# A change to a kernel

A Trainium2 kernel in raw Bass for eight cores. Each change is traced through the code before it is run; then its result is given, and at the end why.

## The inputs

From the reference program:

~~~python
kernel_name = 'mk_vit_tower_cls_d1_tok_img1024_r4_9a590f'
~~~

The reference program's inputs, by name, type and shape, before any split over the cores:

~~~text
x: float32 [16, 512, 256, 4]
cls_tok: float32 [1, 1, 256]
L0_tok_weight: float32 [256, 4]
L0_tok_weighted_sum: float32 [256, 256]
L0_attn_W_kv_down: float32 [256, 128]
L0_attn_W_k_up: float32 [128, 256]
L0_attn_W_v_up: float32 [128, 256]
L0_attn_W_q: float32 [256, 256]
L0_attn_W_q_rope: float32 [256, 32]
L0_attn_W_k_rope: float32 [128, 32]
L0_attn_W_o: float32 [256, 256]
L0_ffn_w_up: float32 [1024, 256]
L0_ffn_w_down: float32 [256, 1024]
~~~

## The kernel

This version passes the check below. Parts that the changes do not touch are left out, as marked.

~~~python
from contextlib import ExitStack
import concourse.bass as bass
from concourse import mybir
F32 = mybir.dt.float32
F32R = mybir.dt.float32r
BF16 = mybir.dt.bfloat16
ALU = mybir.AluOpType
ACT = mybir.ActivationFunctionType
AX_X = mybir.AxisListType.X
P = 128
LN_EPS = 1e-5
RMS_EPS = 1e-8
MASKED = -1e30
def constant_layout(head_count, tokens):
    widths = {"identity": P, "ones": P, "head_of": 2 * head_count, "causal": P, "fold": 64, "select": 2,
              "powers": 8, "rope": tokens}
    at, first = {}, 0
# ... lines 18 to 21 left out
def vit_tower_kernel(nc, x, cls_tok, tok_sum, tok_weight, w_kv_down, w_k_up, w_v_up, w_q,
                     w_q_rope, w_k_rope, w_o, w_ffn_up, w_ffn_down, constants, out):
    B, _, PAIRS, KT, PT = x.shape
    T = PAIRS * PT
# ... lines 26 to 29 left out
    FF = w_ffn_up.shape[1]
    H = 16
# ... lines 32 to 34 left out
    GT = FF // P
# ... lines 36 to 38 left out
    HT = H // FT
# ... lines 40 to 46 left out
    RING = 2
# ... lines 48 to 52 left out
    GU = GT // 2
# ... lines 54 to 58 left out
    PT_AT = {0: (0, 0), 1: (1, 0), 3: (1, 3 * P), 2: (2, 0)}
# ... lines 60 to 63 left out
    P_RING = GH + 1
    ctx = ExitStack()
    with ctx:
# ... lines 67 to 70 left out
        bank = [ctx.enter_context(nc.psum_tensor(f"bank{n}", [P, 512], F32)) for n in range(8)]
        const = sb("const", [P, n_const])
        def table(name):
            first, width = at[name]
            return const[:, first:first + width]
        ident = table("identity")
        ones = table("ones")
# ... lines 78 to 102 left out
        h = sb("h", [P, B, TT, D])
# ... lines 104 to 114 left out
        prod = sb("prod", [P, T])
# ... lines 116 to 121 left out
        probs_room = sb("probs_room", [P, P_RING * PW + below_width])
        probs_T = probs_room[:, 0:P_RING * PW].rearrange("p (s n) -> p s n", n=PW)
        oT = sb("oT", [P, NG, T])
        g_first = P_RING * PW - 2 * RING * T
        g_sq = probs_room[:, g_first:g_first + RING * T].rearrange("p (s n) -> p s n", n=T)
        g_sb = probs_room[:, g_first + RING * T:g_first + 2 * RING * T].rearrange("p (s n) -> p s n", n=T)
        late_x = probs_room[:, KT * D:KT * D + XU * T].rearrange("p (u j n) -> p u j n", u=XU, j=2)
# ... lines 129 to 135 stand in the diff
        moments_next = sb("moments_next", [P, TT, 2])
        col = sb("col", [P, 2, TT])
        base = sb("base", [P, 2, TT])
        root = sb("root", [P, 2, TT])
        base_next = sb("base_next", [P, 1, TT])
        root_next = sb("root_next", [P, 1, TT])
        neg_s0 = sb("neg_s0", [P, 2, TT, H])
# ... lines 143 to 152 left out
        assert FT * FF == GT * D == XU * T
# ... lines 154 to 168 left out
        cls_base, cls_root, base_ffn, root_ffn, col_ffn = (
# ... lines 170 to 199 left out
        filled = [sem(f"bank{n}_filled") for n in range(8)]
        drained = [sem(f"bank{n}_drained") for n in range(8)]
# ... lines 202 to 218 left out
        s_g_sum = sem("g_squares_summed")
        s_g_sq = sem("g_squares_ready")
        s_down = sem("down_used")
        s_out = sem("out_rows_ready")
        s_base = sem("power_base_ready")
# ... lines 224 to 248 left out
        parts = [
            {"front": 0, "schedule": SCHEDULE_0},
            {"attend": 0, "front": 1, "schedule": slots_of(f=F_SLOTS, n=N_SLOTS, u=U_SLOTS[0])},
            {"attend": 1, "back": 0, "schedule": slots_of(u=U_SLOTS[1], b=B_SLOTS[0], B=B_SLOTS[1])},
# ... lines 253 to 255 left out
        for which, chunks in (("f", F_CHUNKS), ("n", F_CHUNKS), ("b", B_CHUNKS), ("B", B_CHUNKS),
# ... lines 257 to 260 left out
        EARLY = PAIRS * XU - 1
        na = [sum("attend" in q for q in parts[:k]) for k in range(len(parts) + 1)]
        nf = [sum("front" in q for q in parts[:k]) for k in range(len(parts) + 1)]
        bank_of, fill_of, read_of, before = {}, {}, {}, {}
        fills, reads = [0] * 8, [0] * 8
        def place(unit, n, own_fill=True):
            bank_of[unit], before[unit] = n, reads[n]
# ... lines 268 to 274 stand in the diff
            turn[banks] += 1
        beside_attention = [False]
        def place_filler(unit):
            place_in_turn(unit, FILLERS if beside_attention[0] else ANY)
        def place_half(unit, p):
            if beside_attention[0]:
                place_in_turn(unit, FILLERS)
            else:
                place(unit, 6 + p)
# ... lines 284 to 295 left out
        def place_back(k, p):
            for i in (2 * p, 2 * p + 1):
                place_filler(("oTok", k, i))
# ... lines 299 to 301 left out
            place_filler(("fT1", k, p))
            count_up("features", "fT1", k, p)
            yield
            place_filler(("y", k, p))
# ... lines 306 to 308 left out
                count_up("rows", "normed", k, i)
            yield
            place_filler(("fT2", k, p))
            count_up("features", "fT2", k, p)
            yield
        def place_ffn(image):
            for m in range(G_CHUNKS):
# ... lines 316 to 327 stand in the diff
            for n in range(PAIRS * XU + 1):
                if n and (n - 1) % XU == 0:
                    place_half(("h", k, (n - 1) // XU), (n - 1) // XU)
                yield
            place_filler(("fT0", k, 0))
            count_up("features", "fT0", k, 0)
            yield
            yield
            place_filler(("fT0", k, 1))
            count_up("features", "fT0", k, 1)
            yield
            for unit in (("c", k), ("q", k, 0), ("rot", k), ("k", k, 0), ("rope", k), ("q", k, 1),
                         ("k", k, 1)):
                place_filler(unit)
                yield
            place_filler(("s0", k))
            for _ in range(S0_PIECES):
                yield
            for p in range(PAIRS):
                place_filler(("v", k, p))
# ... lines 348 to 384 left out
        def steps_of(k):
            first = H * attended.index(k)
# ... lines 387 to 408 left out
        for k, part in enumerate(parts):
# ... lines 410 to 412 left out
            if "attend" in part:
                for g in range(NG):
                    place(("o", k, g), 7, own_fill=False)
# ... lines 416 to 422 left out
        def full(*unit):
            return filled[bank_of[unit]], fill_of[unit]
        def read(*unit):
            return drained[bank_of[unit]], read_of[unit]
        def of(*unit):
            return bank[bank_of[unit]]
        def weight_part(n):
            return slice(n * n_w // W_CHUNKS, (n + 1) * n_w // W_CHUNKS)
        def ternary_part(n):
            return slice(n * TERNARY_WIDTH, (n + 1) * TERNARY_WIDTH)
        def tokens_done(k, u):
            p, n = divmod(u, XU)
            if n == XU - 1:
                return full("h", k, p)
            return s_tok_used, (PAIRS * nf[k] + p) * (XU - 1) + n + 1
        def down_done(u):
            (image, p), n = divmod(u // GU, PAIRS), u % GU
            if n == GU - 1:
# ... lines 441 to 450 stand in the diff
                       "e": ffn(1), "w": weights(), "c": cls(), "u": ternary(), "t": cls_row()}
            for k, part in enumerate(parts):
                def slots(part=part, k=k):
                    for slot in range(3 * len(steps_of(k))):
                        for which in part["schedule"][slot]:
                            next(fillers[which])
                        yield
# ... lines 458 to 465 left out
        def ring_of(k):
            return 2 * RING if k == 0 else RING
        def xT(half, k, u):
            n = u % ring_of(k)
            return xT_halves[half][:, n, :] if n < RING else (q_stack, k_stack)[half][:, GH + n, :]
# ... lines 471 to 480 left out
        with nc.Block() as block:
            @block.sync
            def _(sp):
# ... lines 484 to 497 left out
                def load_stack(image, j):
                    t, first = divmod(2 * j, HT)
                    slot = 2 * (j % GH)
                    for w, stack in ((0, q_stack), (1, k_stack)):
                        rows = scratch[image, w, t].rearrange("r p n -> (r p) n") \
                            .rearrange("(rows j) n -> rows j n", j=HT)
                        sp.dma_start(stack[0:CONTENT, slot:slot + 2, :].bitcast(F32),
                                     rows[:, first:first + 2, :]).then_inc(s_stack[j % GH], 16)
# ... lines 506 to 518 left out
                def project(k, image, t):
                    for w, name in ((0, "q"), (1, "k")):
                        sp.wait_ge(*read(name, k, t))
# ... lines 522 to 544 left out
                def next_pair(k, j):
                    last = j - GH if j >= GH else j + H // 2 - GH
                    sp.wait_ge(*full("sT", k, 2 * last + 1, 2))
# ... lines 548 to 554 left out
                sp.wait_ge(*read("rope", 0))
# ... lines 556 to 578 left out
                sp.wait_ge(*read("rope", 1))
# ... lines 580 to 602 left out
                sp.wait_ge(s_stored, 16 * B + 16 * PAIRS * B)
                for t in range(FT):
                    sp.wait_ge(s_scratch[t], 16 * 4 * B)
            @block.gpsimd
            def _(pool):
                nc.gpsimd.memset(warm[:, :], 0.0).then_inc(s_warm, 1)
                pool.wait_ge(s_tok_in, 32)
                for d in range(DIN // 2, DIN):
                    nc.gpsimd.tensor_tensor(tok_prod[:, FT * d:FT * (d + 1), :], sum_T,
                                            weight_all[:, d:d + 1, :].broadcast_to([P, FT, D]),
                                            ALU.mult).then_inc(s_tok_prod[1], 1)
                def raise_base(base, root, rows, cols, *norm):
                    pool.wait_ge(s_base, raises[norm])
                    nc.gpsimd.tensor_tensor(root[0:rows, :, cols], base[0:rows, :, cols],
                                            powers[0:rows, :, cols], ALU.pow).then_inc(s_root, 1)
                def attend(k, image, slot):
                    for step in steps_of(k):
                        at = step - LAG - 1
                        if head_at(at):
                            for u in range(1, 3):
                                pool.wait_ge(*read("sT", *head_at(at), u))
                            for tiles in DIAGONAL:
                                first, last = (512 * PT_AT[j][0] + PT_AT[j][1] for j in tiles)
                                pair = probs_T[:, at % P_RING, first:2 * last - first].rearrange(
# ... lines 627 to 652 left out
                def cls():
# ... lines 654 to 661 left out
                    pool.wait_ge(*full("cls", 3))
# ... lines 663 to 687 left out
                def front(k, image):
                    for n in range(F_CHUNKS):
                        if n in (PAIRS * XU - 2, PAIRS * XU + 1):
                            p = int(n > PAIRS * XU)
                            cols = slice(2 * p, 2 * p + 2)
# ... lines 693 to 699 left out
                def back(k, image, p):
                    pool.wait_ge(s_p0, na[k])
                    pool.wait_ge(s_ternary, WEIGHTS * TERNARY_STEPS)
                    for i in (2 * p, 2 * p + 1):
                        nc.gpsimd.tensor_tensor(
# ... lines 705 to 707 left out
                            ALU.mult).then_inc(s_p0v0, 1)
                        yield
                    yield
                    raise_base(base, root, P, slice(2 * p, 2 * p + 2), "norm", k, p)
                    yield
                    yield
                    yield
                def ffn(image):
                    for m in range(G_CHUNKS):
# ... lines 717 to 734 stand in the diff
            def _(act):
                def copy(dst, src):
                    return nc.scalar.activation(dst, src, ACT.Copy)
                def load(dst, src, semaphore):
                    act.dma_start(dst, src).then_inc(semaphore, 16)
                def load_rope(j):
# ... lines 741 to 745 left out
                def attend(k, image, slot):
                    for step in steps_of(k):
                        head = head_at(step - LAG)
                        def exponentials(u):
# ... lines 750 to 752 left out
                            act.wait_ge(*full("sT", *head, u))
                            nc.scalar.activation(
                                probs_T[:, at % P_RING, 512 * u:512 * u + n], of("sT", *head, u)[:, 0:n], ACT.Exp,
                                scale=SCALE).then_inc(drained[bank_of[("sT", *head, u)]], 1)
# ... lines 757 to 759 left out
                        if pair_at(step):
                            m = (step - 3) // 2
                            if m >= 2:
                                act.wait_ge(*full("sT", *head_at(2 * m - 3), 2))
                            unit = ("m", *pair_at(step))
                            act.wait_ge(*full(*unit))
                            copy(q_cross[parts[unit[1]]["attend"]][2 * DR:CROSS, m % 2, :],
                                 of(*unit)[2 * DR:CROSS, :]
                                 ).then_inc(drained[bank_of[unit]], 1)
# ... lines 769 to 778 left out
                        if head_at(at) and at % GH == GH - 1:
                            now, hd = head_at(at)
                            act.wait_ge(s_pv, (at + 1) // GH)
                            if hd == GH - 1 and "back" in parts[now]:
                                for i in range(TT):
                                    act.wait_ge(*full("oTok", now, i))
                            copy(oT[:, hd // GH, :], bank[7][:, :]).then_inc(drained[7], 1)
# ... lines 786 to 809 left out
                def features_hi(k, stage, p, halves=(fT_hi, fT_lo)):
                    act.wait_ge(*full(stage, k, p))
                    copy(halves[0][:, :, p * PT:(p + 1) * PT],
                         of(stage, k, p)[:, :].rearrange("p (f n) -> p f n", f=FT)).then_inc(s_fT_hi, 1)
# ... lines 814 to 822 left out
                def ffn(image):
                    for m in range(G_CHUNKS):
                        if m < PAIRS * GU:
                            unit, u = ("g", image, *divmod(m, GU)), PAIRS * GU * image + m
                            act.wait_ge(*full(*unit))
                            if u >= RING:
                                act.wait_ge(s_g_split, u - RING + 1)
                            nc.scalar.activation(g_sb[:, m % RING, :], of(*unit)[:, :], ACT.Gelu
                                                 ).then_inc(drained[bank_of[unit]], 1)
                            act.wait_ge(*read(*unit))
                            if u >= RING:
                                act.wait_ge(*squares_summed(u - RING))
                            nc.scalar.activation(g_sq[:, m % RING, :], g_sb[:, m % RING, :], ACT.Square
                                                 ).then_inc(s_g_sq, 1)
                        yield
                def front(k, image):
                    def take_h(p):
                        act.wait_ge(*full("h", k, p))
                        copy(h[:, image, 2 * p:2 * p + 2, :].rearrange("p i n -> p (i n)"),
                             of("h", k, p)[:, :]).then_inc(drained[bank_of[("h", k, p)]], 1)
# ... lines 843 to 865 left out
                    act.wait_ge(*full("c", k))
                    copy(cT_hi, of("c", k)[:, :]).then_inc(s_half, 1)
# ... lines 868 to 871 left out
                    def half(name, w, t):
                        act.wait_ge(*full(name, k, t))
                        copy(qk[:, w, 0, t, :], of(name, k, t)[:, :]).then_inc(s_half, 1)
# ... lines 875 to 883 left out
                    act.wait_ge(*full("rope", k))
                    copy(rope[:, 0, :], of("rope", k)[0:2 * DR, :]).then_inc(s_half, 1)
# ... lines 886 to 890 left out
                    if k == 0:
                        act.wait_ge(*read("rope", 0))
# ... lines 893 to 898 left out
                    for u in range(PAIRS):
                        act.wait_ge(*full("v", k, u))
# ... lines 901 to 905 left out
                        last.then_inc(drained[bank_of[("v", k, u)]], 1)
# ... lines 907 to 909 left out
            def _(dve):
# ... lines 911 to 918 left out
                for d in range(DIN // 2):
                    nc.vector.tensor_tensor(tok_prod[:, FT * d:FT * (d + 1), :], sum_T,
                                            weight_all[:, d:d + 1, :].broadcast_to([P, FT, D]),
                                            ALU.mult).then_inc(s_tok_prod[0], 1)
# ... lines 923 to 932 left out
                def features_lo(k, stage, p, halves=(fT_hi, fT_lo)):
                    dve.wait_ge(s_fT_hi, counts[("features", stage, k, p)])
                    cols = slice(p * PT, (p + 1) * PT)
                    low(halves[1][:, :, cols], of(stage, k, p)[:, :].rearrange("p (f n) -> p f n", f=FT),
                        halves[0][:, :, cols]).then_inc(drained[bank_of[(stage, k, p)]], 1)
# ... lines 938 to 942 left out
                def norm_row(src, dst, rms, *norm):
# ... lines 944 to 953 left out
                    nc.vector.tensor_scalar(dst, src, mean, scale if rms else rstd,
                                            ALU.subtract, ALU.mult).then_inc(s_cls, 1)
                def take(n, dst, src):
                    dve.wait_ge(*full("cls", n))
                    nc.vector.tensor_copy(dst, src).then_inc(drained[bank_of[("cls", n)]], 1)
# ... lines 959 to 970 left out
                def cls():
# ... lines 972 to 983 left out
                    dve.wait_ge(*full("cls", 2))
# ... lines 985 to 994 left out
                    nc.vector.tensor_copy(k0_rope[:, :], tiny[:, 13:14].broadcast_to([P, H])
                                          ).then_inc(drained[bank_of[("cls", 2)]], 1)
                    yield
                    dve.wait_ge(*full("cls", 3))
                    nc.vector.tensor_copy(v0_all[:, :], of("cls", 3)[:, 0:D])
                    nc.vector.tensor_tensor(row[0:1, 0, :], of("cls", 3)[0:1, 256:256 + D], row[0:1, 0, :],
                                            ALU.add).then_inc(drained[bank_of[("cls", 3)]], 1)
                    yield
                def ternary():
                    width = FT * FF // ABS_STEPS
                    for w in range(WEIGHTS):
# ... lines 1006 to 1014 left out
                        dve.wait_ge(*full("total", w))
                        nc.vector.reduce_sum(tiny[:, w:w + 1], of("total", w)[:, 0:ABS_STEPS], AX_X
                                             ).then_inc(drained[bank_of[("total", w)]], 1)
                        dve.wait_ge(*read("total", w))
                        link(nc.vector.tensor_scalar(tiny[:, 2 + w:3 + w], tiny[:, w:w + 1],
                                                     1.0 / (D * FF), 0.5, ALU.mult, ALU.mult))
                        nc.vector.tensor_scalar(tiny[:, 4 + w:5 + w], tiny[:, 2 + w:3 + w], -1.0, None,
                                                ALU.mult).then_inc(s_bounds, 1)
# ... lines 1023 to 1031 left out
                def cls_row():
                    dve.wait_ge(*read("cls", 3))
# ... lines 1034 to 1036 left out
                    dve.wait_ge(*read("cls", 4))
# ... lines 1038 to 1040 left out
                    dve.wait_ge(*full("cls", 5))
                    nc.vector.reduce_sum(tiny[:, 48:56], of("cls", 5)[:, 0:2 * GT].rearrange(
                        "p (g c) -> p g c", c=2), AX_X).then_inc(drained[bank_of[("cls", 5)]], 1)
                    dve.wait_ge(*read("cls", 5))
                    nc.vector.engine_nop().then_inc(s_cls, 1)
# ... lines 1046 to 1052 left out
                    dve.wait_ge(*full("cls", 6))
# ... lines 1054 to 1060 left out
                    nc.vector.reciprocal(tiny[0:1, 2:3], tiny[0:1, 1:2]
                                         ).then_inc(drained[bank_of[("cls", 6)]], 1)
                    yield
                    dve.wait_ge(*read("cls", 6))
                    dve.wait_ge(*full("cls", 7))
                    nc.vector.scalar_tensor_tensor(
                        out=row[0:1, 1, :], in0=of("cls", 7)[0:1, 0:D], scalar=tiny[0:1, 2:3],
                        in1=row[0:1, 0, :], op0=ALU.mult, op1=ALU.add
                        ).then_inc(drained[bank_of[("cls", 7)]], 1)
                    dve.wait_ge(*read("cls", 7))
                    nc.vector.engine_nop().then_inc(s_cls_row, 1)
# ... lines 1072 to 1076 left out
                def attend(k, image, slot):
                    if nf[k]:
                        dve.wait_ge(*read("s0", k - 1))
                    for step in steps_of(k):
                        hd = step % H
                        for u, tiles in enumerate(((2, 0), (3,))):
                            if head_at(step):
                                if u == 0 and hd % 2 == 0 and step >= 2:
                                    dve.wait_ge(s_shift, step // 2)
                                dve.wait_ge(*full("s", k, hd, u))
# ... lines 1087 to 1091 left out
                                last.then_inc(drained[bank_of[("s", k, hd, u)]], 1)
                            slot()
                        if head_at(step) and hd % 2:
                            both = slice(hd - 1, hd + 1)
                            dve.wait_ge(*full("s", k, hd, 2))
                            nc.vector.reduce_max(
                                row_max[:, :, 1:2], of("s", k, hd, 2)[:, :].rearrange("p (j n) -> p j n", j=2),
                                AX_X).then_inc(drained[bank_of[("s", k, hd, 2)]], 1)
                            for unit in ((hd - 1, 1), (hd, 0), (hd, 1), (hd, 2)):
                                dve.wait_ge(*read("s", k, *unit))
# ... lines 1102 to 1108 left out
                def back(k, image, p):
                    tiles = slice(2 * p, 2 * p + 2)
# ... lines 1111 to 1113 left out
                    for i in (2 * p, 2 * p + 1):
                        dve.wait_ge(*full("oTok", k, i))
# ... lines 1116 to 1120 left out
                        nc.vector.tensor_tensor(w, o[:, :, 0:HD], w, ALU.add
                                                ).then_inc(drained[bank_of[("oTok", k, i)]], 1)
                        dve.wait_ge(*read("oTok", k, i))
                        nc.vector.tensor_tensor(
                            rows[:, i, :].rearrange("p (n d) -> p n d", d=HD), w,
                            recip[:, i, :].unsqueeze(2).broadcast_to([P, H, HD]),
                            ALU.mult).then_inc(s_xn_b, 1)
# ... lines 1128 to 1130 left out
                    dve.wait_ge(*full("y", k, p))
                    sums = here[:, tiles, :].rearrange("p i n -> p (i n)")
                    nc.vector.tensor_tensor(sums, of("y", k, p)[:, :], sums, ALU.add
                                            ).then_inc(drained[bank_of[("y", k, p)]], 1)
                    dve.wait_ge(*read("y", k, p))
                    moments_of((2 * p, 2 * p + 1), here, stats, moments)
                    var = moments[:, tiles, 1]
                    nc.vector.tensor_scalar(base[:, 0, tiles], var, 1.0, LN_EPS, ALU.mult, ALU.add)
                    nc.vector.tensor_scalar(base[:, 1, tiles], var, 1.0, 0.0, ALU.mult, ALU.add
                                            ).then_inc(s_base, 1)
                    yield
                    rms, scale, rstd = col[:, 0, tiles], col[:, 1, tiles], root[:, 0, tiles]
                    dve.wait_ge(s_root, raises[("norm", k, p)])
                    link(nc.vector.tensor_tensor(rms, rstd, root[:, 1, tiles], ALU.mult))
                    link(nc.vector.tensor_scalar(rms, rms, RMS_EPS, None, ALU.add))
                    link(nc.vector.reciprocal(rms, rms))
                    link(nc.vector.tensor_tensor(scale, rstd, rms, ALU.mult))
                    for i in (2 * p, 2 * p + 1):
                        norm(rows, here, moments, col[:, 1, :], i).then_inc(s_xn_b, 1)
                    yield
                    features_lo(k, "fT2", p, ffn_in[image])
                    yield
                def ffn(image):
# ... lines 1154 to 1159 stand in the diff
                            u = PAIRS * GU * image + m
                            dve.wait_ge(*read("g", image, *divmod(m, GU)))
                            if u >= G_RING:
                                dve.wait_ge(*down_done(u - G_RING))
# ... lines 1164 to 1179 stand in the diff
                    rms, scale = col_ffn[:, 0, tiles], col_ffn[:, 1, tiles]
                    dve.wait_ge(s_root, raises[("ss", image, p)])
                    link(nc.vector.tensor_scalar(rms, root_ffn[:, 1, tiles], RMS_EPS, None, ALU.add))
                    link(nc.vector.reciprocal(scale, rms))
                    dve.wait_ge(*full("d", image, p))
                    for i in range(2):
                        last = nc.vector.scalar_tensor_tensor(
                            out=(xn, xn_next)[image][:, 2 * p + i, :],
                            in0=of("d", image, p)[:, i * D:i * D + D],
                            scalar=scale[:, i:i + 1], in1=h[:, image, 2 * p + i, :],
                            op0=ALU.mult, op1=ALU.add)
                    last.then_inc(drained[bank_of[("d", image, p)]], 1)
                    dve.wait_ge(*read("d", image, p))
                    nc.vector.engine_nop().then_inc(s_out, 1)
                def front(k, image):
                    done = PAIRS * XU * nf[k]
                    def moments_next_of(p):
                        tiles = slice(2 * p, 2 * p + 2)
                        dve.wait_ge(*read("h", k, p))
                        moments_of((2 * p, 2 * p + 1), h[:, image], stats_next, moments_next)
                        nc.vector.tensor_scalar(base_next[:, 0, tiles], moments_next[:, tiles, 1], 1.0,
                                                LN_EPS, ALU.mult, ALU.add).then_inc(s_base_next, 1)
# ... lines 1202 to 1228 left out
                    def half(unit, dst, src, hi):
                        halves[0] += 1
                        dve.wait_ge(s_half, halves[0])
                        low(dst, src, hi).then_inc(drained[bank_of[unit]], 1)
# ... lines 1233 to 1240 left out
                    dve.wait_ge(*full("rot", k))
                    nc.vector.tensor_tensor(prod[:, :], of("rot", k)[:, :], table("rope"),
                                            ALU.mult).then_inc(drained[bank_of[("rot", k)]], 1)
# ... lines 1244 to 1254 left out
                    dve.wait_ge(*full("s0", k))
# ... lines 1256 to 1258 left out
                    nc.vector.tensor_tensor(neg_s0[:, image, :, :], neg_s0[:, image, :, :], s0[:, :, 1, :],
                                            ALU.subtract).then_inc(drained[bank_of[("s0", k)]], 1)
# ... lines 1261 to 1265 left out
            def _(pe):
                fT = (fT_hi, fT_lo)
                cT = (cT_hi, cT_lo)
                def claim(*unit):
                    if before[unit] > 0:
                        pe.wait_ge(drained[bank_of[unit]], before[unit])
                    return bank[bank_of[unit]]
                def product(dst, pairs, lows=0, lows_ready=()):
                    for n, (lhsT, rhs) in enumerate(pairs):
                        if n == len(pairs) - lows:
                            for ready in lows_ready:
                                pe.wait_ge(*ready)
                        last = nc.tensor.matmul(dst, lhsT, rhs, start=n == 0, stop=n == len(pairs) - 1)
                    return last
                def fill(unit, dst, pairs, *lows):
                    product(dst, pairs, *lows).then_inc(filled[bank_of[unit]], 1)
# ... lines 1282 to 1286 left out
                def transpose_features(k, stage, p, rows, ready, count):
                    dst = claim(stage, k, p)
                    for j in range(2):
                        i = 2 * p + j
                        pe.wait_ge(ready, count(i))
                        for f in range(FT):
                            at_col = f * PT + j * P
                            last = nc.tensor.transpose(dst[:, at_col:at_col + P],
                                                       rows[:, i, f * P:f * P + P], ident)
                    last.then_inc(filled[bank_of[(stage, k, p)]], 1)
                def scores(k, hd, u):
# ... lines 1298 to 1306 left out
                    for n, (i, at_slot, c) in enumerate(products):
                        nc.tensor.matmul(dst[:, c:c + P * (i + 1)], q_stack[0:ROWS, at_slot, i * P:i * P + P],
                                         k_stack[0:ROWS, at_slot, 0:P * (i + 1)], start=n == 0, stop=False,
                                         skip_group_check=True)
# ... lines 1311 to 1317 left out
                    last.then_inc(filled[bank_of[("s", k, hd, u)]], 1)
                def shift_rows(k, m):
# ... lines 1320 to 1325 left out
                    last.then_inc(filled[bank_of[("m", k, m)]], 1)
                def transposed_scores(k, hd, u):
# ... lines 1328 to 1332 left out
                    if u == 0 and hd % 2 == 0:
                        pe.wait_ge(*read("m", k, hd // 2))
                    dst = claim("sT", k, hd, u)
                    tiles = [j for j in (0, 3, 1, 2) if PT_AT[j][0] == u]
                    for j in tiles:
                        c, n = PT_AT[j][1], T - j * P
                        keys = slice(j * P, j * P + P)
                        nc.tensor.matmul(dst[:, c:c + n], k_stack[0:ROWS, slot, keys],
                                         q_stack[0:ROWS, slot, j * P:T],
                                         start=j == tiles[0], stop=False,
                                         skip_group_check=True)
# ... lines 1344 to 1346 left out
                    last.then_inc(filled[bank_of[("sT", k, hd, u)]], 1)
# ... lines 1348 to 1360 left out
                def attend(k, image, slot):
                    for step in steps_of(k):
# ... lines 1363 to 1374 left out
                        if last_head and last_head[1] % GH == GH - 1:
                            part, hd = last_head
                            if hd == GH - 1:
                                for u in range(2):
                                    pe.wait_ge(*read("v", part - 1, u))
# ... lines 1380 to 1389 left out
                def row_to_columns(n, ready):
# ... lines 1391 to 1394 left out
                    last.then_inc(filled[bank_of[("cls", n)]], 1)
# ... lines 1396 to 1398 left out
                def cls():
# ... lines 1400 to 1404 left out
                    pe.wait_ge(*read("cls", 0))
# ... lines 1406 to 1411 left out
                    pe.wait_ge(*read("cls", 1))
# ... lines 1413 to 1421 left out
                    pe.wait_ge(*read("cls", 2))
# ... lines 1423 to 1436 left out
                def cls_row():
# ... lines 1438 to 1446 left out
                    last.then_inc(filled[bank_of[("cls", 5)]], 1)
# ... lines 1448 to 1455 left out
                    last.then_inc(filled[bank_of[("cls", 6)]], 1)
                    yield
                    pe.wait_ge(*read("cls", 6))
# ... lines 1459 to 1461 left out
                    last.then_inc(filled[bank_of[("cls", 7)]], 1)
                    yield
                def back(k, image, p):
                    rows = (xn, xn_next)[image]
                    pe.wait_ge(*read("o", k - 1, NG - 1))
                    for i in (2 * p, 2 * p + 1):
# ... lines 1468 to 1471 left out
                        last.then_inc(filled[bank_of[("oTok", k, i)]], 1)
# ... lines 1473 to 1484 left out
                    last.then_inc(filled[bank_of[("y", k, p)]], 1)
# ... lines 1486 to 1490 left out
                def ffn(image):
                    halves = ffn_in[image]
                    def up(p, n):
                        if n == 0:
                            pe.wait_ge(s_fT_hi, counts[("features", "fT2", 2 + image, p)])
                        dst = claim("g", image, p, n)
                        for j in range(2):
                            ft = 2 * n + j
                            last = product(dst[:, j * PT:j * PT + PT],
                                           [(up_T[:, f, ft * P:ft * P + P],
                                             halves[c][:, f, p * PT:p * PT + PT])
                                            for c in range(2) for f in range(FT)],
                                           FT, [read("fT2", 2 + image, p)] if n + j == 0 else ())
                        last.then_inc(filled[bank_of[("g", image, p, n)]], 1)
                    def down(m):
                        p, n = divmod(m, GU)
                        pe.wait_ge(s_g_split, PAIRS * GU * image + m + 1)
                        dst = claim("d", image, p) if n == 0 else of("d", image, p)
                        for j in range(2):
                            for i in range(2):
                                at_col = j * PT + i * P
                                for c, data in enumerate((g_hi, g_lo)):
                                    last = nc.tensor.matmul(
                                        dst[:, i * D:i * D + D], data[:, m % G_RING, at_col:at_col + P],
# ... lines 1515 to 1542 stand in the diff
                        p, n = divmod(u, XU)
                        unit = PAIRS * XU * nf[k] + u
                        own_weights = k == 0 and p == 0
                        dst = claim("h", k, p) if n == 0 else of("h", k, p)
                        for c, (data, w) in enumerate(((0, tok_hi), (0, tok_lo), (1, tok_hi))):
                            if c < 2 and own_weights:
                                pe.wait_ge((s_tok_hi, s_tok_lo)[c], n + 1)
                            if c != 1:
                                pe.wait_ge((s_xT_hi, s_xT_lo)[data], unit + 1)
                            for j in range(2):
                                for i in range(2):
                                    at_col = j * PT + i * P
                                    last = nc.tensor.matmul(
                                        dst[:, i * D:i * D + D], xT(data, k, u)[:, at_col:at_col + P],
                                        w[:, 2 * n + j, :], start=n + j + i + c == 0,
                                        stop=n == XU - 1 and j == 1 and c == 2, skip_group_check=True)
                        last.then_inc(filled[bank_of[("h", k, p)]] if n == XU - 1 else s_tok_used, 1)
# ... lines 1560 to 1589 left out
                    pe.wait_ge(*read("rot", k))
# ... lines 1591 to 1596 left out
                    for t in range(FT):
                        pe.wait_ge(*read("q", k, t))
                    if k == 0:
                        pe.wait_ge(*read("cls", 2))
                    dst = claim("s0", k)
                    for i in range(TT):
# ... lines 1603 to 1613 left out
                        if i == TT - 1:
                            last.then_inc(filled[bank_of[("s0", k)]], 1)
                        yield
                    for u in range(PAIRS):
# ... lines 1618 to 1623 left out
                        last.then_inc(filled[bank_of[("v", k, u)]], 1)
# ... lines 1625 to 1631 left out
def shape_constants(head_count, tokens, head_dim, rope_dim):
# ... lines 1633 to 1635 left out
    def put(name, value):
        first, n = at[name]
# ... lines 1638 to 1696 left out
~~~

## The check

Each version is built for the chip and then run in the instruction-level simulator with its race detector on. The run must end, and the outputs must be finite and agree with the reference within bounds. A version can fail by a data race, a semaphore race, a deadlock, NaN or inf, wrong values, a read of memory that it has not written, or a refusal by the build. The simulator fills memory that was never written with NaN and refuses most reads of bytes that still belong to an earlier tile.

## Change 1, to the kernel above

~~~diff
--- before.py
+++ after.py
@@ -129,7 +129,6 @@
         g_halves = qk[:, :, :, :, :].rearrange("p w a t n -> p (w a t) n")
         g_hi = g_halves[:, 0:G_RING, :]
         g_lo = g_halves[:, G_RING:2 * G_RING, :]
-        g_acc = prod
         stats = sb("stats", [P, TT, 6])
         moments = sb("moments", [P, TT, 2])
         stats_next = sb("stats_next", [P, TT, 6])
@@ -268,7 +267,8 @@
             fills[n] += own_fill
             reads[n] += 1
             fill_of[unit], read_of[unit] = fills[n], reads[n]
-        SCORES, PROBS, FILLERS, ANY = (0, 1, 6), (2, 3), (4, 5), (0, 1, 2, 3, 4, 5)
+        SCORES, PROBS, FILLERS, ANY = (0, 1, 6), (2, 3), (4, 5), (0, 1, 2, 3, 4)
+        SQUARES = 5
         turn = dict.fromkeys((SCORES, PROBS, FILLERS, ANY), 0)
         def place_in_turn(unit, banks):
             place(unit, banks[turn[banks] % len(banks)])
@@ -316,12 +316,12 @@
                 if m < PAIRS * GU:
                     place_filler(("g", image, *divmod(m, GU)))
                 if m == PAIRS * GU + 1:
-                    place_filler(("ss", image, 1))
                     place_raise("ss", image, 1)
+                if 1 <= m < PAIRS * GU + 1 and (m - 1) % GU == 0:
+                    place(("ss", image, (m - 1) // GU), SQUARES)
                 if 2 <= m < PAIRS * GU + 2 and (m - 2) % GU == 0:
                     place_half(("d", image, (m - 2) // GU), (m - 2) // GU)
                 if m == GU + 1:
-                    place_filler(("ss", image, 0))
                     place_raise("ss", image, 0)
                 yield
         def place_front(k):
@@ -441,10 +441,10 @@
                 return full("d", image, p)
             return s_down, (PAIRS * image + p) * (GU - 1) + n + 1
         def squares_summed(u):
-            pair, n = divmod(u, GU)
-            return s_g_sum, pair * (GU - 1) + max(n, 1)
-        def summed_by_pool(image, p):
-            return GU - 1 if (image, p) == (B - 1, PAIRS - 1) else GU
+            (image, p), n = divmod(u // GU, PAIRS), u % GU
+            if n == GU - 1:
+                return full("ss", image, p)
+            return s_g_sum, (PAIRS * image + p) * (GU - 1) + n + 1
         def run_parts(attend, front, back, ffn, weights, cls, ternary, cls_row):
             fillers = {"f": front(0, 0), "n": front(1, 1), "b": back(2, 0, 0), "B": back(2, 0, 1),
                        "d": back(3, 1, 0), "D": back(3, 1, 1), "g": ffn(0),
@@ -717,18 +717,6 @@
                         if m in (GU + 1, PAIRS * GU + 1):
                             p = int(m > GU + 1)
                             raise_base(base_ffn, root_ffn, P, slice(2 * p, 2 * p + 2), "ss", image, p)
-                        if m < PAIRS * GU and 0 < m % GU < summed_by_pool(image, m // GU):
-                            (p, n), u = divmod(m, GU), PAIRS * GU * image + m
-                            pool.wait_ge(s_g_sq, u + 1)
-                            if n == 1:
-                                if p or image:
-                                    pool.wait_ge(*full("ss", image - (p == 0), 1 - p))
-                                nc.gpsimd.tensor_tensor(g_acc[:, :], g_sq[:, (m - 1) % RING, :],
-                                                        g_sq[:, m % RING, :], ALU.add).then_inc(s_g_sum, 1)
-                            else:
-                                pool.wait_ge(*squares_summed(u - 1))
-                                nc.gpsimd.tensor_tensor(g_acc[:, :], g_acc[:, :], g_sq[:, m % RING, :],
-                                                        ALU.add).then_inc(s_g_sum, 1)
                         yield
                 run_parts(attend, front, back, ffn, weights, cls, ternary, cls_row)
             @block.scalar
@@ -1154,6 +1142,16 @@
                     for t in range(FT):
                         dve.wait_ge(s_scratch[t], 16 * 4 * B)
                     for m in range(G_CHUNKS):
+                        if m in (GU + 1, PAIRS * GU + 1):
+                            p = int(m > GU + 1)
+                            tiles = slice(2 * p, 2 * p + 2)
+                            dve.wait_ge(*full("ss", image, p))
+                            ss = of("ss", image, p)[:, 0:2]
+                            nc.vector.tensor_scalar(base_ffn[:, 0, tiles], ss, 1.0, 1.0, ALU.mult, ALU.add)
+                            nc.vector.tensor_scalar(base_ffn[:, 1, tiles], ss, 1.0 / FF, None, ALU.mult
+                                                    ).then_inc(drained[bank_of[("ss", image, p)]], 1)
+                            dve.wait_ge(*read("ss", image, p))
+                            nc.vector.engine_nop().then_inc(s_base, 1)
                         if m in (GU + 2, PAIRS * GU + 2):
                             final(image, int(m > GU + 2))
                         if m < PAIRS * GU:
@@ -1164,16 +1162,6 @@
                             g = g_sb[:, m % RING, :]
                             link(nc.vector.tensor_copy(g_hi[:, m % G_RING, :], g))
                             low(g_lo[:, m % G_RING, :], g, g_hi[:, m % G_RING, :]).then_inc(s_g_split, 1)
-                        if m in (GU + 1, PAIRS * GU + 1):
-                            p = int(m > GU + 1)
-                            tiles = slice(2 * p, 2 * p + 2)
-                            dve.wait_ge(*full("ss", image, p))
-                            ss = of("ss", image, p)[:, 0:2]
-                            nc.vector.tensor_scalar(base_ffn[:, 0, tiles], ss, 1.0, 1.0, ALU.mult, ALU.add)
-                            nc.vector.tensor_scalar(base_ffn[:, 1, tiles], ss, 1.0 / FF, None, ALU.mult
-                                                    ).then_inc(drained[bank_of[("ss", image, p)]], 1)
-                            dve.wait_ge(*read("ss", image, p))
-                            nc.vector.engine_nop().then_inc(s_base, 1)
                         yield
                 def final(image, p):
                     tiles = slice(2 * p, 2 * p + 2)
@@ -1515,28 +1503,26 @@
                                         down_T[:, 2 * n + j, :], start=n + j + i + c == 0,
                                         stop=n == GU - 1 and j + c == 2, skip_group_check=True)
                         last.then_inc(filled[bank_of[("d", image, p)]] if n == GU - 1 else s_down, 1)
-                    def sum_squares(p):
-                        first_unit, n = GU * (PAIRS * image + p), summed_by_pool(image, p)
-                        pe.wait_ge(*squares_summed(first_unit + n - 1))
-                        if n < GU:
-                            pe.wait_ge(s_g_sq, first_unit + GU)
-                        dst = claim("ss", image, p)
+                    def sum_squares(m):
+                        p, n = divmod(m, GU)
+                        pe.wait_ge(s_g_sq, PAIRS * GU * image + m + 1)
+                        dst = claim("ss", image, p) if n == 0 else of("ss", image, p)
                         for i in range(2):
-                            last = product(dst[:, i:i + 1],
-                                           [(squares[:, j * PT + i * P:j * PT + i * P + P], ones[:, 0:1])
-                                            for squares in (g_acc, g_sq[:, (GU - 1) % RING, :])[:1 + GU - n]
-                                            for j in range(2)])
-                        last.then_inc(filled[bank_of[("ss", image, p)]], 1)
+                            for j in range(2):
+                                at_col = j * PT + i * P
+                                last = nc.tensor.matmul(
+                                    dst[:, i:i + 1], g_sq[:, m % RING, at_col:at_col + P],
+                                    ones[:, 0:1], start=n + i + j == 0,
+                                    stop=n == GU - 1 and j == 1, skip_group_check=True)
+                        last.then_inc(filled[bank_of[("ss", image, p)]] if n == GU - 1 else s_g_sum, 1)
                     pe.wait_ge(s_ternary, WEIGHTS * TERNARY_STEPS)
                     for m in range(G_CHUNKS):
                         if m < PAIRS * GU:
                             up(*divmod(m, GU))
-                        if m == PAIRS * GU + 1:
-                            sum_squares(1)
                         if 2 <= m < PAIRS * GU + 2:
                             down(m - 2)
-                        if m == GU + 1:
-                            sum_squares(0)
+                        if 1 <= m < PAIRS * GU + 1:
+                            sum_squares(m - 1)
                         yield
                 def front(k, image):
                     def tokens(u):
~~~

### Trace

1. The hunks, in order.
- `g_acc = prod` goes; `prod` stays.
- `ANY` loses bank 5; `SQUARES = 5` is new; `FILLERS` stays `(4, 5)`.
- `ss` units are placed on bank 5, at m = 1 and m = GU+1 of `place_ffn`.
- `squares_summed` is rewritten and `summed_by_pool` goes.
- Pool's adds into `g_acc` go, with their waits on `s_g_sq`, `full("ss")` and `squares_summed`.
- The DVE block that reads `ss` moves ahead of `final` and the split in its trip.
- PE's `sum_squares` becomes one call per chunk m, accumulating in bank 5, and increments `s_g_sum` or `filled[5]`.

2. Sizes. `FT * FF == GT * D == XU * T` with GU = GT // 2 and `RING = 2`. GU itself depends on FF; GU = 4 and PAIRS = 2 serve as sample numbers, so the chunks m = 0..7 carry data and `sum_squares(m-1)` runs on trips 1..8.

3. Counts of `s_g_sum`. PE increments it once for each chunk with n < GU-1. For u = 0, `(PAIRS*0+0)*3+0+1 = 1`. For u = 2 the value is 3. For u = 3, n = GU-1 and the wait is on `full("ss",0,0)`, which is where PE puts that increment. For u = 4 (p = 1, n = 0) it is 1*3+0+1 = 4, the fourth increment. For u = 8 (image 1, p = 0, n = 0) it is 2*3+1 = 7, after six from image 0. The counts match, and PE is now the only printed incrementer.

4. Reuse of `g_sq`. ACT writes slot m % 2 after `act.wait_ge(*squares_summed(u - RING))`. For u = 2 it waits for 1, which the last of the four matmuls of chunk 0 raises. The Trainium skill's TensorE page says matmuls complete in program order, so all four reads are over. For u = 5 the wait is `full("ss",0,0)`, chunk 3. For u = 8 it is u = 6: 1*3+2+1 = 6. For u = 9 it is `full("ss",0,1)`. On the read side, `pe.wait_ge(s_g_sq, PAIRS * GU * image + m + 1)` waits for the square of the very chunk. Both directions are ordered.

5. Do the two columns in one bank sum correctly? Trip n = 0: i = 0, j = 0 has start, which clears the bank's written bits and writes column 0. i = 0, j = 1 adds to column 0. i = 1, j = 0 has no start and finds column 1's bits clear, so it overwrites. i = 1, j = 1 adds. In n = 1..3 all add. By the skill's PSUM page, a single first flag for groups on disjoint columns of one bank is a working idiom. The stop flags fall on j = 1 of the last n for each column, and `skip_group_check=True` covers the interleaving. Column i gets `at_col = j*PT + i*P`, the same token columns as the removed product, over all GU chunks. The value is the full sum of squares that `1.0 / FF` expects.

6. Can another unit start in bank 5 between chunks? In `place_filler` the choice is `FILLERS if beside_attention[0] else ANY`. If `ffn` ran beside attention, a `g` unit on bank 5 would claim it after an undrained `ss` and PE would stop. The printed attention parts carry f, n, u and then u, b, B; neither schedule contains "g" or "e". The `ffn` slots are therefore in the later part or parts, whose lines 253 to 255 are left out, as is the line that sets `beside_attention`. Without attention there, `ANY` avoids 5 and `place_half` gives 6 and 7. The `cls` placements are left out too, and nothing printed puts one in bank 5 between chunks.

7. Claims of bank 5. `ss(0,0)` claims after the last filler of the attention parts has drained. `ss(0,1)` is claimed on PE trip 5 and waits for `ss(0,0)` to be drained. DVE drains that on trip 5, after `full("ss",0,0)` from PE trip 4. DVE's preceding trip 4 needs only `read("g")` of chunk 4 and an earlier `down`. PE on trip 5 first does `up(1,1)` and `down(3)`; `down(3)` needs split 3, from DVE trip 3. No cycle closes. Image 1 repeats this, `ss(1,0)` waiting for `ss(0,1)`, drained on DVE trip 9 of image 0.

8. Does the moved DVE block stall others? At trip GU+1 = 5 it now waits before split 5. The wait is for PE trip 4: `up(1,0)`, `down(2)` and `sum_squares(3)`. `sum_squares(3)` needs square 3; ACT's square 3 needs `squares_summed(1)`, PE trip 2. ACT's gelu 3 needs split count 2, already given. At trip 9 the wait is for PE trip 8, `down(6)` and `sum_squares(7)`, both fed by trips up to 7. Even ahead of the split, the wait comes after everything it needs.

9. ACT against PE: PE trip m waits for square m-1, and ACT's square m-1 waits for sum m-3, on PE trip m-2. The chain always points back. Gelu m needs `up(m)`, issued before `sum_squares(m-1)` in the same trip, so ACT is not starved.

10. Rotation over five banks. A claim waits for the unit five places earlier rather than six. In the front, q1 would follow c's bank, k1 q0's, s0 rot's, v0 k0's and v1 rope's, if the turn is undisturbed. c is drained to make `cT_lo`, which rot needs; PE already waits for rot and for q before s0. The same front and back generators are also placed on the two banks of `FILLERS` in parts 1 and 2, a tighter rotation, so their drains do not need work six units on. The `g` units drain in ACT's own trip. The ordering of the part 0 extras is partly left out, but nothing printed shows a unit held across five later ones.

11. Pool's lost waits. What remains in its `ffn` is `raise_base`, with `pool.wait_ge(s_base, raises[norm])`. DVE raises `s_base` only after `read("ss")`, so `base_ffn` is complete. Is `root_ffn` overwritten for image 1 while `final(0,0)` reads it? `final(0,0)` ends with a wait on `read("d")`, and DVE reaches the image 1 block afterwards, so the increment that frees Pool comes later. `place_raise` keeps its trip, so the order of the raises stands.

12. DVE's neighbours. The two `tensor_scalar` read only PSUM and write disjoint rows of `base_ffn`. `base_ffn[:, :, 0:2]` from image 0 was read by Pool before `s_root`, and `final` waited for that. The split afterwards touches `g_hi` and `g_lo`. The collision rule is kept: DVE reads bank 5 only after `full`, and PE re-enters only after `drained[5]`.

13. Operands: `g_sq` slices of 128 columns as stationary and `ones[:, 0:1]` as moving were both in the removed product; the output is fp32 PSUM. No printed use of `g_acc` or `summed_by_pool` is left. No space is added.

14. Weighing: counts, accumulation bits, slot reuse and wait cycles all close. The riskiest new access is the `ss` sum held open in bank 5 across GU trips; it is closed by `ANY` without 5 together with `claim("ss", image, p) if n == 0`, subject to the unprinted placement of the last parts. The forecast is a pass.

Verdict before the run: it passes the check (chance of passing: 87 in 100).

### Result

The version passed the check. It also gave the right result on a Trainium2 chip.

## Why change 1 passed

A near version failed with a data race:

~~~text
PsumBankConflict: PSUM bank conflict (core 0): DVE READ(bank5) and the earlier PE WRITE(bank5) both use PSUM bank 5, partitions 0-31, and nothing orders them: the earlier instruction is PE instruction #1313 and engine DVE is only synchronized with PE instructions through #1301.
Prior Instruction I-3567 :  PE Matmult out=[dt.float32@bank5_set+3:[[512, 128], [1, 1]]] in=[dt.float32@const_set+128:[[1002, 128], [1, 1]], dt.float32@probs_room_set+4736:[[6656, 128], [1, 128]]] start_tensor_calc=False stop_tensor_calc=False tile_size=(128, 128) tile_position=(0, 0)  update:S[g_squares_summed]++1
[cut]
~~~

From that version to this one:

~~~diff
--- before.py
+++ after.py
@@ -1143,4 +1143,14 @@
                         dve.wait_ge(s_scratch[t], 16 * 4 * B)
                     for m in range(G_CHUNKS):
+                        if m in (GU + 1, PAIRS * GU + 1):
+                            p = int(m > GU + 1)
+                            tiles = slice(2 * p, 2 * p + 2)
+                            dve.wait_ge(*full("ss", image, p))
+                            ss = of("ss", image, p)[:, 0:2]
+                            nc.vector.tensor_scalar(base_ffn[:, 0, tiles], ss, 1.0, 1.0, ALU.mult, ALU.add)
+                            nc.vector.tensor_scalar(base_ffn[:, 1, tiles], ss, 1.0 / FF, None, ALU.mult
+                                                    ).then_inc(drained[bank_of[("ss", image, p)]], 1)
+                            dve.wait_ge(*read("ss", image, p))
+                            nc.vector.engine_nop().then_inc(s_base, 1)
                         if m in (GU + 2, PAIRS * GU + 2):
                             final(image, int(m > GU + 2))
@@ -1153,15 +1163,4 @@
                             link(nc.vector.tensor_copy(g_hi[:, m % G_RING, :], g))
                             low(g_lo[:, m % G_RING, :], g, g_hi[:, m % G_RING, :]).then_inc(s_g_split, 1)
-                        if m in (GU + 1, PAIRS * GU + 1):
-                            p = int(m > GU + 1)
-                            tiles = slice(2 * p, 2 * p + 2)
-                            dve.wait_ge(*full("ss", image, p))
-                            first = PAIRS * (PAIRS * image + p)
-                            ss = of("ss", image, p)[:, first:first + 2]
-                            nc.vector.tensor_scalar(base_ffn[:, 0, tiles], ss, 1.0, 1.0, ALU.mult, ALU.add)
-                            nc.vector.tensor_scalar(base_ffn[:, 1, tiles], ss, 1.0 / FF, None, ALU.mult
-                                                    ).then_inc(drained[bank_of[("ss", image, p)]], 1)
-                            dve.wait_ge(*read("ss", image, p))
-                            nc.vector.engine_nop().then_inc(s_base, 1)
                         yield
                 def final(image, p):
@@ -1508,13 +1507,11 @@
                         p, n = divmod(m, GU)
                         pe.wait_ge(s_g_sq, PAIRS * GU * image + m + 1)
-                        first_of_all = m == 0 and image == 0
-                        dst = claim("ss", image, p) if first_of_all else of("ss", image, p)
-                        first = PAIRS * (PAIRS * image + p)
+                        dst = claim("ss", image, p) if n == 0 else of("ss", image, p)
                         for i in range(2):
                             for j in range(2):
                                 at_col = j * PT + i * P
                                 last = nc.tensor.matmul(
-                                    dst[:, first + i:first + i + 1], g_sq[:, m % RING, at_col:at_col + P],
-                                    ones[:, 0:1], start=first_of_all and i + j == 0,
+                                    dst[:, i:i + 1], g_sq[:, m % RING, at_col:at_col + P],
+                                    ones[:, 0:1], start=n + i + j == 0,
                                     stop=n == GU - 1 and j == 1, skip_group_check=True)
                         last.then_inc(filled[bank_of[("ss", image, p)]] if n == GU - 1 else s_g_sum, 1)
~~~

Bank 5 holds every `ss` sum. The easiest break is PE starting the next pair's sums while DVE still reads the finished pair's columns.

`dst = claim("ss", image, p) if n == 0 else of("ss", image, p)` prevents it. At each later pair's first chunk PE waits on `drained[5]`, which DVE's second `tensor_scalar` of the preceding pair raises. DVE in turn reads only after `full("ss", image, p)`, so the two engines alternate.

The near version claimed only at `first_of_all` and gave each pair its own columns, `first + i`. The message names a PE write at `bank5_set+3` that updates `g_squares_summed`. With two pairs per image, column 3 is `first = 2`, i = 1: image 0, p = 1. The write has start false. DVE was ordered only through PE #1301, and the write is #1313. The message as shown does not print the DVE instruction. Among the `ss` reads it can only be the one for image 0, p = 0, because each later one waits for a `full` that PE raises after this write.

Separate columns do not help. The rule, from the message and the Trainium skill's PSUM page alike, goes by bank and 32-partition quadrant, not by address.

The same step also moved the DVE read ahead of the split. The claim alone with the old position was not run. In the printed code the move shortens PE's wait; the claim gives the order.

The trace in hindsight. The forecast was right. Steps 7 and 12 decided it: the claim of `ss(0,1)` waits until DVE has drained `ss(0,0)`, and "PE re-enters only after `drained[5]`". That is the order the near version lacked. Step 5 covers the restart of the written bits.



GU = 4 in step 2 was a sample. Steps 6 and 10 rested partly on left-out schedules and `cls` placements. The pass settles, for this check and the reported chip run, that no unseen unit breaks the open sum in bank 5 and that five banks in `ANY` suffice.

To carry over. When an accumulator over many chunks is kept in one PSUM bank, check that the first matmul of each new group waits for the other engine's read of the previous group, even where the groups use different columns.
